# A change to a kernel

A Trainium2 kernel in raw Bass. Each change is traced through the code before it is run; then its result is given, and at the end why.

## The inputs

From the reference program:

~~~python
kernel_name = 'mk_seq_postln_d1_jaxref_r8_5803a8'
~~~

The reference program's inputs, by name, type and shape:

~~~text
L0_attn_x: float32 [16, 512, 128]
L0_attn_wg_w: float32 [128, 128]
L0_attn_wg_b: float32 [128]
L0_attn_wq_w: float32 [128, 128]
L0_attn_wq_b: float32 [128]
L0_attn_wk_w: float32 [128, 128]
L0_attn_wk_b: float32 [128]
L0_attn_wv_w: float32 [128, 128]
L0_attn_wv_b: float32 [128]
L0_attn_out_w: float32 [128, 128]
L0_attn_out_b: float32 [128]
L0_ffn_gate_w: float32 [16, 128]
L0_ffn_Wg: float32 [16, 512, 128]
L0_ffn_Wu: float32 [16, 512, 128]
L0_ffn_Wd: float32 [16, 128, 512]
L0_ffn_Sg: float32 [256, 128]
L0_ffn_Su: float32 [256, 128]
L0_ffn_Sd: float32 [128, 256]
~~~

## The kernel

This version passes the check below. Parts that the changes do not touch are left out, as marked.

~~~python
from contextlib import ExitStack
import numpy as np
import concourse.bass as bass
from concourse import mybir
F32 = mybir.dt.float32
F32R = mybir.dt.float32r
F16 = mybir.dt.float16
U16 = mybir.dt.uint16
I32 = mybir.dt.int32
ACT = mybir.ActivationFunctionType
ALU = mybir.AluOpType
AX = mybir.AxisListType
P = 128
D = 128
HEADS = 16
HD = D // HEADS
NB = 16
SEQ = 512
TPB = SEQ // P
T = NB * SEQ
NT = T // P
E = 16
CAP = 2 * T // E
ST = CAP // P
HALF = CAP // 2
HT = ST // 2
I = 512
IC = I // P
SC = 2
ROW = D + E
NC = NT // 8
LN_EPS = 1e-5
WEIGHTS_AT = (0, 4, 6)
LAG = 2
FT = 8
NG = NT // FT
FG = 4
C_IDENT, C_HEAD, C_SAME, C_PREF, C_UPPER, C_DIFF, C_SEL2, C_SLOT, C_BLK, C_END = np.cumsum(
    [0, P, P, P, P, P, P, HEADS, ST, E]).tolist()
def constants():
    c = np.zeros((P, C_END), np.float32)
    r, q = np.arange(P)[:, None], np.arange(P)[None, :]
    c[:, C_IDENT:C_IDENT + P] = r == q
    c[:, C_HEAD:C_HEAD + P] = r // HD == q // HD
    c[:, C_SAME:C_SAME + P] = r % E == q % E
    c[:, C_PREF:C_PREF + P] = (r % E == q % E) & (r // E < q // E)
    c[:, C_UPPER:C_UPPER + P] = r < q
    c[:, C_DIFF:C_DIFF + P] = (r == q) * 1.0 - (r == q - 1) * 1.0
    c[:, C_SEL2:C_SEL2 + HEADS] = 2.0 * (r // HD == np.arange(HEADS)[None, :])
    c[:, C_SLOT:C_SLOT + ST] = r + P * np.arange(ST)[None, :]
    c[:, C_BLK:C_BLK + E] = r >= 1
    return c
def program(nc, x, xT, wq, wkvg, wo, bcols, brow, bo, consts, iota, gateT, wsgu, wsd, wgu, wd, out):
    with ExitStack() as ctx:
        def sb(name, shape, dt=F32):
            return ctx.enter_context(nc.sbuf_tensor(name, shape, dt))
        def region(name, size):
            whole = sb(name, [P, size])
            def layout():
                at = [0]
                def carve(shape, dt=F32):
                    n = int(np.prod(shape[1:]))
                    assert at[0] + n <= size
                    part = whole[:, at[0]:at[0] + n]
                    at[0] += n
                    if dt != F32:
                        part = part.bitcast(dt)
                    dims = "abcd"[:len(shape) - 1]
                    sizes = dict(zip(dims, shape[1:]))
                    return part.rearrange(f"p ({' '.join(dims)}) -> p {' '.join(dims)}", **sizes)
                return carve
            return layout
        def sem(name):
            return ctx.enter_context(nc.semaphore(name))
        def wait(eng, s, v):
            if not (isinstance(v, int) and v <= 0):
                eng.wait_ge(s, v)
        def wait_apart(eng, s, v):
            wait(eng, s, v)
            if not isinstance(v, int):
                eng.sem_inc(s_apart, 1)
        def landed(i, par, ndma=1):
            return 16 * ndma * (i // 2 + 1) if isinstance(i, int) else (i - par) * (8 * ndma) + 16 * ndma
        def live(b, n=NB):
            return not isinstance(b, int) or 0 <= b < n
        def sweep(eng, step, lag, peel=4, first=0, stop=NB):
            for i in range(first, peel):
                step(i, i % 2)
            with eng.Fori(peel // 2, stop // 2) as j:
                step(j * 2, 0)
                step(j * 2 + 1, 1)
            for i in range(stop, stop + lag):
                step(i, i % 2)
        rows = nc.dram_tensor("rows", [T, ROW], F32, kind="Internal").ap()
        acc = nc.dram_tensor("acc", [T, D], F32, kind="Internal").ap()
# ... lines 96 to 99 left out
        cst = sb("cst", [P, C_END])
        ident = cst[:, C_IDENT:C_IDENT + P]
        headmask = cst[:, C_HEAD:C_HEAD + P]
# ... lines 103 to 105 left out
        headsel2 = cst[:, C_SEL2:C_SEL2 + HEADS]
        slotno = cst[:, C_SLOT:C_SLOT + ST]
        ident16 = sb("ident16", [P, P], F16)
        diff16 = sb("diff16", [P, P], F16)
        iota16 = sb("iota16", [P, CAP], F16)
        wq_s, wo_s = sb("wq_s", [P, D]), sb("wo_s", [P, D])
        wkvg_s = sb("wkvg_s", [P, 3 * D])
        bcol = sb("bcol", [P, 1])
        q1bias, nqbias = sb("q1bias", [P, 1]), sb("nqbias", [P, 1])
        bpair = sb("bpair", [33, 3, TPB * D], F32R)
        onespair = sb("onespair", [33, P], F32R)
        bo_s = sb("bo_s", [P, TPB, D])
        neghalf = sb("neghalf", [P, FT])
        gateT_s = sb("gateT_s", [P, E])
        wsgu_s = sb("wsgu_s", [P, 2, SC * P])
        wsd_s = sb("wsd_s", [P, SC, D])
        work = region("work", 16640)
        at = work()
        xTb = at([P, 2, SEQ])
        xt, xb, x1 = (at([P, 2, TPB, D]) for _ in range(3))
        x1Ts = at([P, 2, SEQ])
        nk, kf, gate = (at([P, 2, TPB, D]) for _ in range(3))
        v1 = at([P, 2, TPB, D + 1])
        nq, qf = at([P, 2, SEQ]), at([P, 2, SEQ])
        kvks = at([P, 2, D + HEADS])
        den, rden = at([P, 2, TPB, HEADS]), at([P, 2, TPB, HEADS])
        y1, y = at([P, 2, TPB, D]), at([P, 2, TPB, D])
        yT = at([P, 2, SEQ])
        bns = at([P, TPB, 6])
        mv = at([P, 2, TPB, 2])
        veps, rstd = at([P, 2, TPB]), at([P, 2, TPB])
        LG = sb("LG", [P, NT, E])
        S = sb("S", [P, 8, NT // 8, E])
        SE = sb("SE", [P, CAP])
# ... lines 140 to 150 left out
        M = sb("M", [P, E, NT])
        G = sb("G", [P, E, NT])
# ... lines 153 to 156 left out
        U = sb("U", [P, CAP], F16)
# ... lines 158 to 161 left out
        at = work()
# ... lines 163 to 169 left out
        eoT = at([P, 2, HALF])
        score = at([P, 2, ST])
        eo = at([P, 2, ST, D])
        at = work()
        fbns, fmv = at([P, FT, 6]), at([P, 2, FT, 2])
        fveps, frstd, fshift = (at([P, 2, FT]) for _ in range(3))
        with nc.sbuf_tensor("X1", [P, NT, D], F32) as X1, nc.sbuf_tensor("X1T", [P, T], F32) as X1T:
            pass
        brow_s = X1T
# ... lines 179 to 182 left out
        bank = [ctx.enter_context(nc.psum_tensor(f"bank{n}", [P, 512], F32)) for n in range(6)]
        wide = ctx.enter_context(nc.psum_tensor("wide", [P, 2, 512], F32))
        psK, psV, psG, psQ, psN, psOT = bank
        psYT, psKB = wide[:, 0, :], wide[:, 1, :]
        ND = D + HEADS
        kb_kv, kb_nd, kb_lg = psKB[:, 0:D + 1], psKB[:, ND:2 * ND], psKB[:, 2 * ND:2 * ND + TPB * E]
        psN3 = psN[:, 0:(TPB - 1) * ND].rearrange("p (t n) -> p t n", n=ND)
        psSG, psSU, psSO, psTOT = bank[0:2], bank[2:4], bank[4], bank[5]
        psX, psGG, psUU = bank[0:2], bank[2:4], bank[4:6]
        psXT = psGG
        s_apart, s_pool0, s_dve0, s_bhi, s_blo, s_qb = (sem(n) for n in ("s_apart", "s_pool0", "s_dve0", "s_bhi", "s_blo", "s_qb"))
        s_wproj, s_wattn, s_wlater, s_iota, s_cast = (sem(n) for n in ("s_wproj", "s_wattn", "s_wlater", "s_iota", "s_cast"))
        s_xT = [sem(f"s_xT{n}") for n in range(2)]
        s_xt = [sem(f"s_xt{n}") for n in range(2)]
        s_kps, s_vps, s_qps, s_gps = (sem(n) for n in ("s_kps", "s_vps", "s_qps", "s_gps"))
        s_nk, s_ek, s_v, s_nq, s_eq, s_gate = (sem(n) for n in ("s_nk", "s_ek", "s_v", "s_nq", "s_eq", "s_gate"))
        s_kf, s_qf, s_xb = sem("s_kf"), sem("s_qf"), sem("s_xb")
        s_kbps, s_kvks, s_ndps = (sem(n) for n in ("s_kbps", "s_kvks", "s_ndps"))
        s_den, s_rden, s_y1, s_y, s_ytps, s_yT = (sem(n) for n in ("s_den", "s_rden", "s_y1", "s_y", "s_ytps", "s_yT"))
        s_ops, s_r, s_bns, s_mv, s_veps, s_rstd, s_ln = (
            sem(n) for n in ("s_ops", "s_r", "s_bns", "s_mv", "s_veps", "s_rstd", "s_ln"))
        s_x1tps, s_x1Ts, s_lgps, s_lg, s_X1, s_X1T = (
            sem(n) for n in ("s_x1tps", "s_x1Ts", "s_lgps", "s_lg", "s_X1", "s_X1T"))
        s_row = [sem(f"s_row{n}") for n in range(2)]
# ... lines 207 to 217 left out
        s_trps, s_xhi, s_xlo, s_whi, s_wlo, s_idxs, s_score, s_eoT, s_backps = (
            sem(n) for n in ("s_trps", "s_xhi", "s_xlo", "s_whi", "s_wlo", "s_idxs", "s_score", "s_eoT", "s_backps"))
        s_ggps, s_uups, s_gg, s_h, s_hhi, s_hlo, s_eops, s_eo = (
            sem(n) for n in ("s_ggps", "s_uups", "s_gg", "s_h", "s_hhi", "s_hlo", "s_eops", "s_eo"))
        s_fin = [sem(f"s_fin{n}") for n in range(FG)]
        s_fbns, s_fmv, s_fveps, s_frstd, s_fshift, s_flast, s_fln, s_out = (
            sem(n) for n in ("s_fbns", "s_fmv", "s_fveps", "s_frstd", "s_fshift", "s_flast", "s_fln", "s_out"))
        NPROJ, NATTN, NLATER = 5, 4, 3
        NPOOL0, NDVE0 = 5, 4
        NTOP, NREST = 14, 16
        SOFT = 5
        SPLIT = NC - 1
        NCOUNT = NTOP + 1 + NREST
        block = ctx.enter_context(nc.Block())
        @block.sync
        def _(sp):
            def attention(i, par):
                if live(i):
                    wait(sp, s_gps, i - 1)
                    sp.dma_start(xTb[:, par, :], xT[bass.ds(i, 1)].rearrange("o p n -> p (o n)")).then_inc(s_xT[par], 16)
                    wait(sp, s_xb, i - 1)
                    sp.dma_start(xt[:, par], x_tok[:, bass.ds(i * TPB, TPB), :]).then_inc(s_xt[par], 16)
                if isinstance(i, int) and i == 0:
                    for dst, src in ((cst[:, :], consts), (bo_s[:, :, :], bo.unsqueeze(1).broadcast_to([P, TPB, D])),
                                     (wo_s[:, :], wo), (gateT_s[:, :], gateT)):
                        sp.dma_start(dst, src).then_inc(s_wattn, 16)
                    for dst, src in ((SE[:, :], iota), (wsgu_s[:, :, :], wsgu), (wsd_s[:, :, :], wsd)):
                        sp.dma_start(dst, src).then_inc(s_wlater, 16)
                if live(i - 2):
                    wait(sp, s_ln, i - 1)
                    sp.dma_start(rows_tok[:, bass.ds((i - 2) * TPB, TPB), 0:D], x1[:, par]).then_inc(s_row[par], 16)
            sp.dma_start(wkvg_s[:, :], wkvg).then_inc(s_wproj, 16)
            sweep(sp, attention, LAG)
            def weights(e, par):
                wait(sp, s_wlo, (e - 1) * 3)
                sp.dma_start(wgu_s[:, par], wgu[bass.ds(e, 1)].rearrange("o p g i -> p (o g) i")).then_inc(s_wt[par], 16)
                sp.dma_start(wd_s[:, par], wd[bass.ds(e, 1)].rearrange("o p c d -> p (o c) d")).then_inc(s_wt[par], 16)
            for par in range(2):
                sp.wait_ge(s_row[par], 16 * (NB // 2))
            for s in (s_X1, s_X1T, s_lgps, s_y, s_yT):
                sp.wait_ge(s, NB)
            for e in range(2):
                weights(e, e)
            sp.wait_ge(s_soft, 2 * SOFT)
            for g in range(8):
                sp.dma_start(rows_tok.rearrange("p (c g) r -> p g c r", g=8)[:, g, :, D:ROW], S[:, g]).then_inc(s_score_rows, 16)
            def shared(i, par):
                b, q = i - 1, 1 - par
                if live(b):
                    wait(sp, s_acc, b + 1)
                    sp.dma_start(acc_tok[:, bass.ds(b * TPB, TPB), :], so[:, q]).then_inc(s_accst[q], 16)
            sweep(sp, shared, 1)
            sweep(sp, weights, 0, first=2)
            for par in range(2):
                sp.wait_ge(s_scat[par], 16 * ST * (E // 2))
            def load(g, k):
                wait(sp, s_fbns, g - FG + 1)
                sp.dma_start(X1[:, bass.ds(g * FT, FT), :], acc_tok[:, bass.ds(g * FT, FT), :]).then_inc(s_fin[k], 16)
            for k in range(FG):
                load(k, k)
            with sp.Fori(1, NG // FG) as j:
                for k in range(FG):
                    load(j * FG + k, k)
            with sp.Fori(0, NG) as g:
                sp.wait_ge(s_fln, g + 1)
                sp.wait_ge(s_flast, g + 1)
                sp.dma_start(out_tok[:, bass.ds(g * FT, FT), :], X1[:, bass.ds(g * FT, FT), :]).then_inc(s_out, 16)
            sp.wait_ge(s_out, 16 * NG)
        @block.gpsimd
        def _(pool):
# ... lines 288 to 294 left out
            def attention(i, par):
                b, q = i - 1, 1 - par
                if live(i):
                    pool.wait_ge(s_xt[par], landed(i, par))
                    wait(pool, s_r, i - 1)
                    pool.tensor_tensor(xb[:, par], xt[:, par], bo_s[:, :, :], ALU.add).then_inc(s_xb, 1)
                if live(i - 2):
                    wait(pool, s_ln, i - 1)
                    pool.tensor_copy(X1[:, bass.ds((i - 2) * TPB, TPB), :], x1[:, par]).then_inc(s_X1, 1)
                if live(b):
                    wait_apart(pool, s_mv, b + 1)
                    pool.tensor_scalar(veps[:, q], mv[:, q, :, 1], LN_EPS, None, ALU.add).then_inc(s_veps, 1)
                    wait(pool, s_veps, b + 1)
                    pool.tensor_tensor(rstd[:, q], veps[:, q], neghalf[:, 0:TPB], ALU.pow).then_inc(s_rstd, 1)
            sweep(pool, attention, LAG)
            def shared(i, par):
                b, q = i - 1, 1 - par
                if live(i):
                    for c in range(SC):
                        wait(pool, s_suc, i * SC + c + 1)
                        wait(pool, s_sops, i - 1)
                        pool.tensor_tensor(hs[:, par, c], sgg[:, c], suc[:, c], ALU.mult).then_inc(s_hs, 1)
                if live(b):
                    wait(pool, s_so, b + 1)
                    pool.tensor_tensor(so[:, q], so[:, q], X1[:, bass.ds(b * TPB, TPB), :], ALU.add).then_inc(s_acc, 1)
# ... lines 320 to 323 left out
            def routed(i, par):
                b, d, q = i - 4, i - 1, 1 - par
                if live(b):
                    if isinstance(b, int) and b == 0:
                        for n in range(2):
                            pool.wait_ge(s_accst[n], 16 * (NB // 2))
                    if not (isinstance(b, int) and b == 0):
                        wait_apart(pool, s_scat[q], landed(b - 1, q, ST))
                    for h in range(2):
                        wait_apart(pool, s_eo, b * 2 + h + 1)
                        for a in range(h * HT, h * HT + HT):
                            pool.indirect_dma_start(out=acc[:, :],
                                                    out_offset=bass.IndirectOffsetOnAxis(ap=idxs[:, par, a:a + 1], axis=0),
                                                    in_=eo[:, par, a, :], in_offset=None, compute_op=ALU.add
                                                    ).then_inc(s_scat[par], 16)
                if live(d):
                    wait(pool, s_trps, (d - 1) * 2)
                    wait(pool, s_score, d - 1)
                    wait_apart(pool, s_idx, d + 1)
                    for a in range(ST):
                        pool.indirect_dma_start(out=xg[:, q, a, :], out_offset=None, in_=rows[:, :],
                                                in_offset=bass.IndirectOffsetOnAxis(ap=idx[:, q, a:a + 1], axis=0)
                                                ).then_inc(s_gath[q][a // HT], 16)
            sweep(pool, routed, 4, 6)
            def final(g, p):
                wait(pool, s_flast, g - 1)
                wait(pool, s_fln, g - 1)
                wait_apart(pool, s_fmv, g + 1)
                pool.tensor_scalar(fveps[:, p], fmv[:, p, :, 1], LN_EPS, None, ALU.add).then_inc(s_fveps, 1)
                wait(pool, s_fveps, g + 1)
                pool.tensor_tensor(frstd[:, p], fveps[:, p], neghalf[:, :], ALU.pow).then_inc(s_frstd, 1)
            for g in range(2):
                final(g, g)
            with pool.Fori(1, NG // 2) as j:
                final(j * 2, 0)
                final(j * 2 + 1, 1)
        @block.scalar
        def _(act):
            for row in (0, 32):
                act.dma_start(brow_s[row:row + 1, 0:3 * TPB * D], brow).then_inc(s_wproj, 16)
            act.dma_start(bcol[:, :], bcols).then_inc(s_wproj, 16)
            act.dma_start(wq_s[:, :], wq).then_inc(s_wproj, 16)
            act.wait_ge(s_wproj, 16 * NPROJ)
            act.wait_ge(s_dve0, NDVE0)
            act.wait_ge(s_pool0, NPOOL0)
            for n in range(3):
                for row in (0, 32):
                    act.activation(bpair[row:row + 1, n, :], brow_s[row:row + 1, n * TPB * D:(n + 1) * TPB * D], ACT.Copy).then_inc(s_bhi, 1)
            act.wait_ge(s_qb, 2)
            def attention(i, par):
                b, q = i - 1, 1 - par
                if live(i):
                    wait(act, s_kps, i + 1)
                    wait(act, s_kf, i - 1)
                    act.activation(nk[:, par], psK[:, :].rearrange("p (t d) -> p t d", d=D), ACT.Relu, scale=-1.0).then_inc(s_nk, 1)
                    wait(act, s_nk, i + 1)
                    act.activation(nk[:, par], nk[:, par], ACT.Exp, scale=-1.0).then_inc(s_ek, 1)
                    wait(act, s_vps, i + 1)
                    wait(act, s_kbps, i - 1)
                    act.activation(v1[:, par, :, 0:D], psV[:, :].rearrange("p (t d) -> p t d", d=D), ACT.Copy).then_inc(s_v, 1)
                if live(i):
                    wait(act, s_qps, i + 1)
                    wait(act, s_qf, i - 1)
                    act.activation(nq[:, par], psQ[:, :], ACT.Relu, bias=nqbias[:, :], scale=-1.0).then_inc(s_nq, 1)
                    wait(act, s_nq, i + 1)
                    act.activation(nq[:, par], nq[:, par], ACT.Exp, scale=-1.0).then_inc(s_eq, 1)
                if live(i):
                    wait(act, s_gps, i + 1)
                    wait(act, s_y, i - 1)
                    act.activation(gate[:, par], psG[:, :].rearrange("p (t d) -> p t d", d=D), ACT.Tanh, scale=0.5).then_inc(s_gate, 1)
                if live(b):
                    wait(act, s_ytps, b + 1)
                    wait(act, s_ops, b - 1)
                    act.activation(yT[:, q], psYT, ACT.Copy).then_inc(s_yT, 1)
                if live(i - 2):
                    wait(act, s_x1tps, i - 1)
                    wait(act, s_lgps, i - 3)
                    wait(act, s_X1T, i - 3)
                    act.activation(x1Ts[:, par], psOT[:, :], ACT.Copy).then_inc(s_x1Ts, 1)
                if isinstance(i, int) and i == NB:
                    act.wait_ge(s_wlater, 16 * NLATER)
                    act.activation(iota16[:, :], SE[:, :], ACT.Copy).then_inc(s_iota, 1)
                    act.wait_ge(s_soft, 2)
                    act.activation(LG[:, 0:8 * SPLIT, :], LG[:, 0:8 * SPLIT, :], ACT.Exp).then_inc(s_exp, 1)
                if live(i - 2):
                    wait(act, s_lgps, i - 1)
                    act.activation(LG[:, bass.ds((i - 2) * TPB, TPB), :], kb_lg.rearrange("p (t e) -> p t e", e=E),
                                   ACT.Copy).then_inc(s_lg, 1)
                    act.activation(X1T[:, bass.ds((i - 2) * SEQ, SEQ)], x1Ts[:, par], ACT.Copy).then_inc(s_X1T, 1)
# ... lines 413 to 434 left out
            def routed(i, par):
                b, c = i - 3, i - 2
                def high(k):
                    wait(act, s_h, b * 2 * IC + k + 1)
                    wait(act, s_eops, b * 2 - 1 + k // IC)
                    act.activation(hTh[:, k % IC, k // IC * HALF:(k // IC + 1) * HALF], hraw[:, k % 2], ACT.Copy).then_inc(s_hhi, 1)
                for k in range(2 * IC):
                    if live(b):
                        wait(act, s_ggps, b * 2 * IC + k + 1)
                        wait(act, s_h, b * 2 * IC + k - 1)
                        act.activation(gg[:, k % 2], psGG[k % 2][:, :], ACT.Gelu).then_inc(s_gg, 1)
                        if k:
                            high(k - 1)
                    if live(c) and k in WEIGHTS_AT:
                        n = WEIGHTS_AT.index(k)
                        act.wait_ge(s_wt[par], landed(c, par, 2))
                        wait(act, s_eops, (c - 1) * 2)
                        if n < 2:
                            act.activation(wguh[:, par, n, :], wgu_s[:, par, n, :], ACT.Copy).then_inc(s_whi, 1)
                        else:
                            act.activation(wdh[:, par], wd_s[:, par], ACT.Copy).then_inc(s_whi, 1)
                if live(b):
                    high(2 * IC - 1)
                for h in range(2):
                    if live(b):
                        wait(act, s_eops, b * 2 + h + 1)
                        wait(act, s_backps, b * 2 - 1 + h)
                        act.activation(eoT[:, h], psX[h][:, :], ACT.Copy).then_inc(s_eoT, 1)
                    if live(c):
                        wait(act, s_trps, c * 2 + h + 1)
                        wait(act, s_uups, (c - 1) * 2 * IC + (h + 1) * IC)
                        act.activation(xgTh[:, h * HALF:(h + 1) * HALF], psXT[h][:, :], ACT.Copy).then_inc(s_xhi, 1)
            act.wait_ge(s_acc, NB)
            sweep(act, routed, 3, 6)
            def final(g, p):
                wait(act, s_fshift, g + 1)
                for a in range(FT - 1):
                    v = X1[:, bass.ds(g * FT + a, 1), :].rearrange("p o d -> p (o d)")
                    last = act.activation(v, v, ACT.Identity, bias=fshift[:, p, a:a + 1], scale=frstd[:, p, a:a + 1])
                last.then_inc(s_fln, 1)
# ... lines 475 to 478 left out
        def _(dve):
            dve.memset(bpair[:, :, :].bitcast(F32), 0.0).then_inc(s_dve0, 1)
            dve.memset(onespair[:, :].bitcast(F32), 0.0).then_inc(s_dve0, 1)
            dve.wait_ge(s_dve0, 2)
            for row in (0, 32):
                dve.memset(onespair[row:row + 1, :].bitcast(F32), 1.0).then_inc(s_dve0, 1)
            dve.wait_ge(s_wproj, 16 * NPROJ)
            dve.tensor_scalar(q1bias[:, :], bcol[:, :], 1.0, None, ALU.add).then_inc(s_qb, 1)
            dve.tensor_scalar(nqbias[:, :], bcol[:, :], -1.0, None, ALU.mult).then_inc(s_qb, 1)
            for n in range(3):
                dve.wait_ge(s_bhi, 2 * n + 2)
                low = bpair[32:33, n, :]
                dve.tensor_tensor(low, brow_s[32:33, n * TPB * D:(n + 1) * TPB * D], low.bitcast(F32), ALU.subtract).then_inc(s_blo, 1)
            dve.wait_ge(s_qb, 2)
            def less_maximum(c0, c1, n):
                some = slice(8 * c0, 8 * c1)
                dve.wait_ge(s_lg, 8 * c1 // TPB)
                dve.tensor_reduce(stat[:, 0, some], LG[:, some, :], AX.X, ALU.max).then_inc(s_soft, 1)
                dve.wait_ge(s_soft, n + 1)
                dve.tensor_tensor(LG[:, some, :], LG[:, some, :], stat[:, 0, some].unsqueeze(2).broadcast_to([P, 8 * (c1 - c0), E]),
                                  ALU.subtract).then_inc(s_soft, 1)
            def inverse_sum(c0, c1, n):
                some = slice(8 * c0, 8 * c1)
                dve.wait_ge(s_exp, n // SOFT + 1)
                dve.tensor_reduce(stat[:, 1, some], LG[:, some, :], AX.X, ALU.add).then_inc(s_soft, 1)
                dve.wait_ge(s_soft, n + 3)
                dve.reciprocal(stat[:, 2, some], stat[:, 1, some]).then_inc(s_soft, 1)
            def scores(c0, c1, n):
                dve.wait_ge(s_soft, n + 4)
                for g in range(8):
                    tiles = slice(8 * c0 + g, 8 * c1, 8)
                    last = dve.tensor_tensor(S[:, g, c0:c1], LG[:, tiles, :], stat[:, 2, tiles].unsqueeze(2).broadcast_to([P, c1 - c0, E]), ALU.mult)
                last.then_inc(s_soft, 1)
            def attention(i, par):
# ... lines 513 to 515 left out
                if live(b):
                    wait(dve, s_ndps, b + 1)
                    dve.tensor_scalar(den[:, q, 0:TPB - 1], psN3[:, :, D:ND], 2e-6, None, ALU.add)
                    dve.tensor_scalar(den[:, q, TPB - 1], kb_nd[:, D:ND], 2e-6, None, ALU.add).then_inc(s_den, 1)
                    wait(dve, s_den, b + 1)
                    dve.reciprocal(rden[:, q], den[:, q]).then_inc(s_rden, 1)
# ... lines 522 to 529 left out
                    wait(dve, s_ytps, b - 1)
                    dve.scalar_tensor_tensor(y[:, q], gate[:, q], 1.0, y1[:, q], ALU.add, ALU.mult).then_inc(s_y, 1)
                if live(i - 2):
                    wait(dve, s_rstd, i - 1)
# ... lines 534 to 540 left out
                if live(i):
                    wait(dve, s_ek, i + 1)
                    wait(dve, s_kbps, i - 1)
                    dve.scalar_tensor_tensor(kf[:, par], psK[:, :].rearrange("p (t d) -> p t d", d=D), 1.0, nk[:, par],
                                             ALU.add, ALU.max).then_inc(s_kf, 1)
                    wait(dve, s_eq, i + 1)
                    wait(dve, s_ndps, i - 1)
                    dve.scalar_tensor_tensor(qf[:, par], psQ[:, :], q1bias[:, :], nq[:, par], ALU.add, ALU.max).then_inc(s_qf, 1)
                    if isinstance(i, int) and i == 0:
                        dve.wait_ge(s_wattn, 16 * NATTN)
                    wait(dve, s_kbps, i + 1)
                    wait(dve, s_ndps, i - 1)
                    dve.tensor_tensor(kvks[:, par, 0:D], kb_kv[:, 0:D], headmask, ALU.mult)
                    dve.tensor_scalar(kvks[:, par, D:ND], headsel2, kb_kv[:, D:D + 1], None, ALU.mult).then_inc(s_kvks, 1)
                if live(b):
                    wait(dve, s_ops, b + 1)
                    wait(dve, s_xb, b + 1)
                    if not (isinstance(b, int) and b < 2):
                        dve.wait_ge(s_row[q], landed(b - 2, q))
                    wait(dve, s_X1, b - 1)
                    wait(dve, s_x1tps, b - 1)
                    dve.tensor_tensor(x1[:, q], psOT[:, :].rearrange("p (t d) -> p t d", t=TPB), xb[:, q], ALU.add).then_inc(s_r, 1)
                    wait(dve, s_r, b + 1)
                    wait(dve, s_mv, b)
# ... lines 565 to 573 left out
            less_maximum(SPLIT, NC, SOFT)
            dve.tensor_copy(ident16[:, :], ident).then_inc(s_cast, 1)
            dve.tensor_copy(diff16[:, :], cst[:, C_DIFF:C_DIFF + P]).then_inc(s_cast, 1)
            inverse_sum(SPLIT, NC, SOFT)
            scores(SPLIT, NC, SOFT)
# ... lines 579 to 587 left out
            def search(bits, n, k, par):
                q = 1 - par
                wait(dve, s_cand, n - 1)
                dve.tensor_scalar(junk[:, :], bits[:, :], cand[:, :], None, ALU.is_ge, ALU.add, accum_out=cnt[:, :]).then_inc(s_cnt, 1)
                dve.tensor_scalar(bit[:, q:q + 1], bit[:, par:par + 1], 0.5, None, ALU.mult).then_inc(s_bit, 1)
                dve.wait_ge(s_tot, k)
                dve.tensor_scalar(step[:, :], psTOT[:, 0:1], quota[:, :], bit[:, par:par + 1], ALU.is_ge, ALU.mult).then_inc(s_step, 1)
                dve.wait_ge(s_bit, n + 2 * (1 + (bits is rest)))
                dve.wait_ge(s_step, n)
                dve.scalar_tensor_tensor(cand[:, :], step[:, :], bit[:, q:q + 1], cand[:, :], ALU.subtract, ALU.add).then_inc(s_cand, 1)
            for n in (1, 2):
                search(top, n, n, (n - 1) % 2)
# ... lines 600 to 654 left out
            def first_slots(e):
                wait_apart(dve, s_cps, e)
                dve.tensor_scalar(U[:, :], iota16[:, :], off[:, bass.ds(e, 1)], None, ALU.is_ge).then_inc(s_U, 1)
# ... lines 658 to 665 left out
                def weights_low(n):
                    wait(dve, s_whi, c * 3 + n + 1)
                    if n < 2:
                        dve.tensor_tensor(wgul[:, par, n, :], wgu_s[:, par, n, :], wguh[:, par, n, :].bitcast(F32),
                                          ALU.subtract).then_inc(s_wlo, 1)
                    else:
                        dve.tensor_tensor(wdl[:, par], wd_s[:, par], wdh[:, par].bitcast(F32), ALU.subtract).then_inc(s_wlo, 1)
                def low(k):
                    part = slice(k // IC * HALF, (k // IC + 1) * HALF)
                    wait(dve, s_hhi, b * 2 * IC + k + 1)
                    dve.tensor_tensor(hTl[:, k % IC, part], hraw[:, k % 2], hTh[:, k % IC, part].bitcast(F32),
                                      ALU.subtract).then_inc(s_hlo, 1)
# ... lines 678 to 737 left out
            def shared_product(i, par):
                dve.wait_ge(s_hs, i * SC)
                for c in range(SC):
                    dve.wait_ge(s_suc, i * SC + c + 1)
                    dve.wait_ge(s_sops, i - 1)
                    dve.tensor_tensor(hs[:, par, c], sgg[:, c], suc[:, c], ALU.mult).then_inc(s_hs, 1)
            def shared_sum(b, q):
                dve.wait_ge(s_so, b + 1)
                dve.wait_ge(s_acc, b)
                dve.tensor_tensor(so[:, q], so[:, q], X1[:, b * TPB:(b + 1) * TPB, :], ALU.add).then_inc(s_acc, 1)
            routed(0, 0)
            shared_product(NB - 1, 1)
# ... lines 750 to 753 left out
            def final(g, k):
                p = k % 2
                dve.wait_ge(s_fin[k], 16 * (g // FG + 1) if isinstance(g, int) else (g - k) * 4 + 16)
                wait(dve, s_fmv, g)
                for a in range(FT):
                    last = dve.bn_stats(fbns[:, a, :], X1[:, bass.ds(g * FT + a, 1), :].rearrange("p o d -> p (o d)"))
                last.then_inc(s_fbns, 1)
                wait(dve, s_flast, g - 1)
                wait_apart(dve, s_fbns, g + 1)
                for a in range(FT):
                    last = dve.bn_aggr(fmv[:, p, a, :], fbns[:, a, :])
                last.then_inc(s_fmv, 1)
            def shift(g, k):
                p = k % 2
                wait(dve, s_frstd, g + 1)
                wait(dve, s_fln, g - 1)
                dve.scalar_tensor_tensor(fshift[:, p], fmv[:, p, :, 0], -1.0, frstd[:, p], ALU.mult, ALU.mult).then_inc(s_fshift, 1)
                v = X1[:, bass.ds(g * FT + FT - 1, 1), :].rearrange("p o d -> p (o d)")
                dve.tensor_scalar(v, v, fmv[:, p, FT - 1, 0:1], frstd[:, p, FT - 1:FT], ALU.subtract, ALU.mult).then_inc(s_flast, 1)
            for k in range(FG):
                final(k, k)
# ... lines 775 to 780 left out
            shift(NG - 1, FG - 1)
        @block.tensor
        def _(pe):
            pe.wait_ge(s_wproj, 16 * NPROJ)
            pe.wait_ge(s_dve0, NDVE0)
            pe.wait_ge(s_pool0, NPOOL0)
            def project(ps, i, par, n):
                if isinstance(i, int) and i == 0:
                    pe.wait_ge(s_blo, n + 1)
                pe.matmul(ps[:, :], onespair[:, :], bpair[:, n, :], start=True, stop=False)
                for a in range(TPB):
                    last = pe.matmul(ps[:, a * D:(a + 1) * D], xTb[:, par, a * P:(a + 1) * P], wkvg_s[:, n * D:(n + 1) * D],
                                     start=False, stop=(a == TPB - 1))
                return last
            def attention(i, par):
                b, q = i - 1, 1 - par
                if live(i):
                    pe.wait_ge(s_xT[par], landed(i, par))
                    wait(pe, s_kf, i)
                    project(psK, i, par, 0).then_inc(s_kps, 1)
                    wait(pe, s_v, i)
                    project(psV, i, par, 1).then_inc(s_vps, 1)
                    wait(pe, s_qf, i)
                    pe.matmul(psQ[:, :], wq_s[:, :], xTb[:, par], start=True, stop=True).then_inc(s_qps, 1)
                    wait(pe, s_gate, i)
                    project(psG, i, par, 2).then_inc(s_gps, 1)
                if isinstance(i, int) and i == 1:
                    pe.wait_ge(s_wattn, 16 * NATTN)
                if live(b):
                    wait(pe, s_y, b + 1)
                    wait(pe, s_yT, b)
                    for a in range(TPB):
                        last = pe.transpose(psYT[:, a * P:(a + 1) * P], y[:, q, a, :], ident)
                    last.then_inc(s_ytps, 1)
                if live(i - 2):
                    wait(pe, s_ln, i - 1)
                    wait(pe, s_r, i - 1)
                    for a in range(TPB):
                        last = pe.transpose(psOT[:, a * P:(a + 1) * P], x1[:, par, a, :], ident)
                    last.then_inc(s_x1tps, 1)
                if live(i):
                    wait(pe, s_kf, i + 1)
                    wait(pe, s_v, i + 1)
                    wait(pe, s_y1, i)
                    wait(pe, s_lg, i - 2)
                    for a in range(TPB):
                        last = pe.matmul(kb_kv, kf[:, par, a, :], v1[:, par, a, :], start=(a == 0), stop=(a == TPB - 1))
                    last.then_inc(s_kbps, 1)
                if live(b):
                    wait(pe, s_yT, b + 1)
                    wait(pe, s_x1Ts, b)
                    for a in range(TPB):
                        last = pe.matmul(psOT[:, a * D:(a + 1) * D], yT[:, q, a * P:(a + 1) * P], wo_s[:, :], start=True, stop=True)
                    last.then_inc(s_ops, 1)
                if live(i - 2):
                    wait(pe, s_x1Ts, i - 1)
                    wait(pe, s_kvks, min(i + 1, NB) if isinstance(i, int) else i + 1)
                    for a in range(TPB):
                        last = pe.matmul(kb_lg[:, a * E:(a + 1) * E], x1Ts[:, par, a * P:(a + 1) * P], gateT_s[:, :], start=True, stop=True)
                    last.then_inc(s_lgps, 1)
                if live(i):
                    wait(pe, s_kvks, i + 1)
                    wait(pe, s_qf, i + 1)
                    for a in range(TPB):
                        nd = psN3[:, a, :] if a < TPB - 1 else kb_nd
                        if a == TPB - 1:
                            wait(pe, s_lg, i - 1)
                        last = pe.matmul(nd, qf[:, par, a * P:(a + 1) * P], kvks[:, par], start=True, stop=True)
                    last.then_inc(s_ndps, 1)
            def count(n):
                wait(pe, s_cnt, n)
                pe.matmul(psTOT[:, 0:1], same_expert, cnt[:, :], start=True, stop=True).then_inc(s_tot, 1)
            COUNTS = 3
            def shared(i, par, counts=COUNTS, middle=None):
                b, q = i - 1, 1 - par
                def between(n):
                    if n <= counts:
                        count((i - 1) * COUNTS + n)
# ... lines 859 to 878 left out
            def turn_scores():
                pe.wait_ge(s_soft, 2 * SOFT)
                for g in range(8):
                    last = pe.transpose(wide[:, g // 4, g % 4 * P:(g % 4 + 1) * P], S[:, g].rearrange("p c e -> p (c e)"), ident)
                last.then_inc(s_sT, 1)
            def tie_sums():
                pe.wait_ge(s_pick, 2)
                pe.matmul(psTOT[:, 0:1], same_expert, tiecnt[:, 0:1], start=True, stop=True)
                pe.matmul(psTOT[:, 1:2], earlier_run, tiecnt[:, 1:2], start=True, stop=True).then_inc(s_pickps, 1)
            def turn_selection():
                pe.wait_ge(s_pick, 7)
                pe.wait_ge(s_cast, 2)
                for g in range(8):
                    last = pe.transpose(psTOT[:, :].bitcast(F16)[:, g * P:(g + 1) * P], sel[:, g * P:(g + 1) * P], ident16[:, :])
                last.then_inc(s_pickps, 1)
            def earlier_partitions():
                pe.wait_ge(s_pick, 11)
                pe.matmul(psTOT[:, 0:E], upper, nsel[:, :], start=True, stop=True).then_inc(s_pickps, 1)
            def differences():
                pe.wait_ge(s_pick, 15)
                pe.wait_ge(s_SE, 1)
                for h in range(2):
                    last = pe.matmul(wide[:, h, :], diff16[:, :], C16[:, h * 8:h * 8 + 8, :].rearrange("p e t -> p (e t)"), start=True, stop=True)
                last.then_inc(s_pickps, 1)
            def slots(i):
                if isinstance(i, int) and i == 0:
                    pe.wait_ge(s_pick, 16)
                wait(pe, s_U, i + 1)
                wait(pe, s_idx, i)
                for a in range(ST):
                    last = pe.matmul(wide[:, a // HT, a % HT * (NT + 1):(a % HT + 1) * (NT + 1)], U[:, a * P:(a + 1) * P],
                                     tab[:, bass.ds(i, 1), :].rearrange("p o t -> p (o t)"), start=True, stop=True)
                last.then_inc(s_cps, 1)
            sweep(pe, attention, 0)
            for s in (s_kf, s_v, s_gate, s_qf):
                pe.wait_ge(s, NB)
            pe.wait_ge(s_wlater, 16 * NLATER)
            shared(0, 0, 0)
            attention(NB, 0)
# ... lines 918 to 936 left out
                pe.wait_ge(s, NB * n)
            pe.wait_ge(s_pick, 16)
            def product(ps, lhs, rhs, first, last):
                pe.matmul(ps, lhs[0], rhs[0], start=first, stop=False)
                pe.matmul(ps, lhs[0], rhs[1], start=False, stop=False)
                return pe.matmul(ps, lhs[1], rhs[0], start=False, stop=last)
            def routed(i, par):
                b, c, q = i - 3, i - 2, 1 - par
                if live(i) and not (isinstance(i, int) and i < 2):
                    slots(i)
                if live(b):
                    wait(pe, s_wlo, b * 3 + 3)
                    for h in range(2):
                        part = slice(h * HALF, (h + 1) * HALF)
                        if h == 0:
                            wait(pe, s_xlo, b * 2 + 1)
                        for m in range(IC):
                            k = h * IC + m
                            if k == 1:
                                wait(pe, s_xlo, b * 2 + 2)
                            chunk = slice(m * P, (m + 1) * P)
                            wait(pe, s_gg, b * 2 * IC + k - 1)
                            wait(pe, s_h, b * 2 * IC + k - 1)
                            x2 = (xgTh[:, part], xgTl[:, part])
                            product(psGG[k % 2][:, :], (wguh[:, q, 0, chunk], wgul[:, q, 0, chunk]), x2, True, True).then_inc(s_ggps, 1)
                            product(psUU[k % 2][:, :], (wguh[:, q, 1, chunk], wgul[:, q, 1, chunk]), x2, True, True).then_inc(s_uups, 1)
                for h in range(2):
                    if live(b):
                        wait(pe, s_hlo, b * 2 * IC + (h + 1) * IC)
                        wait(pe, s_eo, b * 2 - 1 + h)
                        part = slice(h * HALF, (h + 1) * HALF)
                        for m in range(IC):
                            last = product(psX[h][:, :], (wdh[:, q, m, :], wdl[:, q, m, :]), (hTh[:, m, part], hTl[:, m, part]),
                                           m == 0, m == IC - 1)
                        last.then_inc(s_eops, 1)
                    if live(c):
                        pe.wait_ge(s_gath[par][h], landed(c, par, HT))
                        wait(pe, s_gg, (c - 1) * 2 * IC + 2 * IC - 1 + h)
                        for a in range(HT):
                            last = pe.transpose(psXT[h][:, a * P:(a + 1) * P], xg[:, par, h * HT + a, 0:D], ident)
                        last.then_inc(s_trps, 1)
                if live(b):
                    for h in range(2):
                        wait(pe, s_eoT, b * 2 + h + 1)
                        for a in range(HT):
                            last = pe.transpose(psX[h][:, a * P:(a + 1) * P], eoT[:, h, a * P:(a + 1) * P], ident)
                        last.then_inc(s_backps, 1)
            sweep(pe, routed, 3, 6)
def kernel(**inputs):
    import concourse.bacc as bacc
    from concourse.bass_utils import run_bass_kernel_spmd
    g = {k: np.ascontiguousarray(v) for k, v in inputs.items()}
    arrays = {
        "x": g["L0_attn_x"],
        "xT": g["L0_attn_x"].transpose(0, 2, 1),
        "wq": g["L0_attn_wq_w"],
        "wkvg": np.concatenate([g["L0_attn_wk_w"], g["L0_attn_wv_w"], g["L0_attn_wg_w"]], axis=1),
        "wo": g["L0_attn_out_w"],
        "bcols": g["L0_attn_wq_b"][:, None],
        "brow": np.tile(np.stack([g["L0_attn_wk_b"], g["L0_attn_wv_b"], g["L0_attn_wg_b"]]), (1, TPB)).reshape(1, -1),
        "bo": np.broadcast_to(g["L0_attn_out_b"][None, :], (P, D)),
        "consts": constants(),
        "iota": np.broadcast_to(np.arange(CAP, dtype=np.float32)[None, :], (P, CAP)),
        "gateT": g["L0_ffn_gate_w"].T,
        "wsgu": np.stack([g["L0_ffn_Sg"].T, g["L0_ffn_Su"].T], axis=1),
        "wsd": g["L0_ffn_Sd"].T.reshape(SC, P, D).transpose(1, 0, 2),
        "wgu": np.stack([g["L0_ffn_Wg"].transpose(0, 2, 1), g["L0_ffn_Wu"].transpose(0, 2, 1)], axis=2),
        "wd": g["L0_ffn_Wd"].transpose(0, 2, 1).reshape(E, IC, P, D).transpose(0, 2, 1, 3),
    }
    arrays = {f"in_{n}": np.ascontiguousarray(a) for n, a in arrays.items()}
    nc = bacc.Bacc("TRN2", target_bir_lowering=False, num_devices=1)
    args = [nc.dram_tensor(n, a.shape, mybir.dt.from_np(a.dtype), kind="ExternalInput").ap() for n, a in arrays.items()]
    args.append(nc.dram_tensor("out", (NB, SEQ, D), F32, kind="ExternalOutput").ap())
    program(nc, *args)
    r = run_bass_kernel_spmd(nc, [arrays], core_ids=[0])
    return r.results[0]["out"]
~~~

## The check

Each version is built for the chip and then run in the instruction-level simulator with its race detector on. The run must end, and the outputs must be finite and agree with the reference within bounds. A version can fail by a data race, a semaphore race, a deadlock, NaN or inf, wrong values, a read of memory that it has not written, or a refusal by the build. The simulator fills memory that was never written with NaN and refuses most reads of bytes that still belong to an earlier tile. The race detector takes semaphore waits and drains, with what follows from them, as order. Queue order serves between TensorE's matmuls and transposes, except in the row-tile case below; on another engine it does not order a compute instruction's write after an earlier compute instruction's read, whatever the distance. It also counts as data races, when nothing orders them, two engines on one PSUM bank and 32-partition quadrant, reads included; two matmuls from different row tiles of one tiling mode into one bank and quadrant; and two Pool instructions in which different Q7 cores both read or both write the same 16 partitions, the cores being counted from each operand's start partition. A wait on an engine's compute instruction covers its earlier compute instructions. Most reads of SBUF or PSUM bytes last written under another tensor's name are refused, padding included.

## Change 1, to the kernel above

~~~diff
--- before.py
+++ after.py
@@ -50,7 +50,7 @@
     c[:, C_SLOT:C_SLOT + ST] = r + P * np.arange(ST)[None, :]
     c[:, C_BLK:C_BLK + E] = r >= 1
     return c
-def program(nc, x, xT, wq, wkvg, wo, bcols, brow, bo, consts, iota, gateT, wsgu, wsd, wgu, wd, out):
+def program(nc, x, xT, wq, wkvg, wo, bcols, brow, bv, bo, consts, iota, gateT, wsgu, wsd, wgu, wd, out):
     with ExitStack() as ctx:
         def sb(name, shape, dt=F32):
             return ctx.enter_context(nc.sbuf_tensor(name, shape, dt))
@@ -112,8 +112,9 @@
         wkvg_s = sb("wkvg_s", [P, 3 * D])
         bcol = sb("bcol", [P, 1])
         q1bias, nqbias = sb("q1bias", [P, 1]), sb("nqbias", [P, 1])
-        bpair = sb("bpair", [33, 3, TPB * D], F32R)
+        bpair = sb("bpair", [33, 2, TPB * D], F32R)
         onespair = sb("onespair", [33, P], F32R)
+        bv_s = sb("bv_s", [P, D])
         bo_s = sb("bo_s", [P, TPB, D])
         neghalf = sb("neghalf", [P, FT])
         gateT_s = sb("gateT_s", [P, E])
@@ -127,6 +128,7 @@
         nk, kf, gate = (at([P, 2, TPB, D]) for _ in range(3))
         v1 = at([P, 2, TPB, D + 1])
         nq, qf = at([P, 2, SEQ]), at([P, 2, SEQ])
+        kvh = at([P, D])
         kvks = at([P, 2, D + HEADS])
         den, rden = at([P, 2, TPB, HEADS]), at([P, 2, TPB, HEADS])
         y1, y = at([P, 2, TPB, D]), at([P, 2, TPB, D])
@@ -191,13 +193,13 @@
         psX, psGG, psUU = bank[0:2], bank[2:4], bank[4:6]
         psXT = psGG
         s_apart, s_pool0, s_dve0, s_bhi, s_blo, s_qb = (sem(n) for n in ("s_apart", "s_pool0", "s_dve0", "s_bhi", "s_blo", "s_qb"))
-        s_wproj, s_wattn, s_wlater, s_iota, s_cast = (sem(n) for n in ("s_wproj", "s_wattn", "s_wlater", "s_iota", "s_cast"))
+        s_wbias, s_wproj, s_wattn, s_wlater, s_iota, s_cast = (sem(n) for n in ("s_wbias", "s_wproj", "s_wattn", "s_wlater", "s_iota", "s_cast"))
         s_xT = [sem(f"s_xT{n}") for n in range(2)]
         s_xt = [sem(f"s_xt{n}") for n in range(2)]
         s_kps, s_vps, s_qps, s_gps = (sem(n) for n in ("s_kps", "s_vps", "s_qps", "s_gps"))
         s_nk, s_ek, s_v, s_nq, s_eq, s_gate = (sem(n) for n in ("s_nk", "s_ek", "s_v", "s_nq", "s_eq", "s_gate"))
         s_kf, s_qf, s_xb = sem("s_kf"), sem("s_qf"), sem("s_xb")
-        s_kbps, s_kvks, s_ndps = (sem(n) for n in ("s_kbps", "s_kvks", "s_ndps"))
+        s_kbps, s_kvh, s_bv, s_kvks, s_ndps = (sem(n) for n in ("s_kbps", "s_kvh", "s_bv", "s_kvks", "s_ndps"))
         s_den, s_rden, s_y1, s_y, s_ytps, s_yT = (sem(n) for n in ("s_den", "s_rden", "s_y1", "s_y", "s_ytps", "s_yT"))
         s_ops, s_r, s_bns, s_mv, s_veps, s_rstd, s_ln = (
             sem(n) for n in ("s_ops", "s_r", "s_bns", "s_mv", "s_veps", "s_rstd", "s_ln"))
@@ -222,7 +224,7 @@
         s_fin = [sem(f"s_fin{n}") for n in range(FG)]
         s_fbns, s_fmv, s_fveps, s_frstd, s_fshift, s_flast, s_fln, s_out = (
             sem(n) for n in ("s_fbns", "s_fmv", "s_fveps", "s_frstd", "s_fshift", "s_flast", "s_fln", "s_out"))
-        NPROJ, NATTN, NLATER = 5, 4, 3
+        NPROJ, NATTN, NLATER = 3, 5, 3
         NPOOL0, NDVE0 = 5, 4
         NTOP, NREST = 14, 16
         SOFT = 5
@@ -238,7 +240,7 @@
                     wait(sp, s_xb, i - 1)
                     sp.dma_start(xt[:, par], x_tok[:, bass.ds(i * TPB, TPB), :]).then_inc(s_xt[par], 16)
                 if isinstance(i, int) and i == 0:
-                    for dst, src in ((cst[:, :], consts), (bo_s[:, :, :], bo.unsqueeze(1).broadcast_to([P, TPB, D])),
+                    for dst, src in ((cst[:, :], consts), (bv_s[:, :], bv), (bo_s[:, :, :], bo.unsqueeze(1).broadcast_to([P, TPB, D])),
                                      (wo_s[:, :], wo), (gateT_s[:, :], gateT)):
                         sp.dma_start(dst, src).then_inc(s_wattn, 16)
                     for dst, src in ((SE[:, :], iota), (wsgu_s[:, :, :], wsgu), (wsd_s[:, :, :], wsd)):
@@ -360,13 +362,13 @@
         @block.scalar
         def _(act):
             for row in (0, 32):
-                act.dma_start(brow_s[row:row + 1, 0:3 * TPB * D], brow).then_inc(s_wproj, 16)
+                act.dma_start(brow_s[row:row + 1, 0:2 * TPB * D], brow).then_inc(s_wbias, 16)
             act.dma_start(bcol[:, :], bcols).then_inc(s_wproj, 16)
             act.dma_start(wq_s[:, :], wq).then_inc(s_wproj, 16)
-            act.wait_ge(s_wproj, 16 * NPROJ)
+            act.wait_ge(s_wbias, 16 * 2)
             act.wait_ge(s_dve0, NDVE0)
             act.wait_ge(s_pool0, NPOOL0)
-            for n in range(3):
+            for n in range(2):
                 for row in (0, 32):
                     act.activation(bpair[row:row + 1, n, :], brow_s[row:row + 1, n * TPB * D:(n + 1) * TPB * D], ACT.Copy).then_inc(s_bhi, 1)
             act.wait_ge(s_qb, 2)
@@ -482,13 +484,13 @@
             dve.wait_ge(s_dve0, 2)
             for row in (0, 32):
                 dve.memset(onespair[row:row + 1, :].bitcast(F32), 1.0).then_inc(s_dve0, 1)
+            for n in range(2):
+                dve.wait_ge(s_bhi, 2 * n + 2)
+                low = bpair[32:33, n, :]
+                dve.tensor_tensor(low, brow_s[32:33, n * TPB * D:(n + 1) * TPB * D], low.bitcast(F32), ALU.subtract).then_inc(s_blo, 1)
             dve.wait_ge(s_wproj, 16 * NPROJ)
             dve.tensor_scalar(q1bias[:, :], bcol[:, :], 1.0, None, ALU.add).then_inc(s_qb, 1)
             dve.tensor_scalar(nqbias[:, :], bcol[:, :], -1.0, None, ALU.mult).then_inc(s_qb, 1)
-            for n in range(3):
-                dve.wait_ge(s_bhi, 2 * n + 2)
-                low = bpair[32:33, n, :]
-                dve.tensor_tensor(low, brow_s[32:33, n * TPB * D:(n + 1) * TPB * D], low.bitcast(F32), ALU.subtract).then_inc(s_blo, 1)
             dve.wait_ge(s_qb, 2)
             def less_maximum(c0, c1, n):
                 some = slice(8 * c0, 8 * c1)
@@ -548,10 +550,15 @@
                     dve.scalar_tensor_tensor(qf[:, par], psQ[:, :], q1bias[:, :], nq[:, par], ALU.add, ALU.max).then_inc(s_qf, 1)
                     if isinstance(i, int) and i == 0:
                         dve.wait_ge(s_wattn, 16 * NATTN)
+                        dve.tensor_tensor(bv_s[:, :], bv_s[:, :], headmask, ALU.mult).then_inc(s_bv, 1)
                     wait(dve, s_kbps, i + 1)
                     wait(dve, s_ndps, i - 1)
-                    dve.tensor_tensor(kvks[:, par, 0:D], kb_kv[:, 0:D], headmask, ALU.mult)
-                    dve.tensor_scalar(kvks[:, par, D:ND], headsel2, kb_kv[:, D:D + 1], None, ALU.mult).then_inc(s_kvks, 1)
+                    wait(dve, s_kvks, i)
+                    dve.tensor_tensor(kvh[:, :], kb_kv[:, 0:D], headmask, ALU.mult).then_inc(s_kvh, 1)
+                    dve.tensor_scalar(kvks[:, par, D:ND], headsel2, kb_kv[:, D:D + 1], None, ALU.mult)
+                    dve.wait_ge(s_bv, 1)
+                    wait(dve, s_kvh, i + 1)
+                    dve.scalar_tensor_tensor(kvks[:, par, 0:D], bv_s[:, :], kb_kv[:, D:D + 1], kvh[:, :], ALU.mult, ALU.add).then_inc(s_kvks, 1)
                 if live(b):
                     wait(dve, s_ops, b + 1)
                     wait(dve, s_xb, b + 1)
@@ -784,26 +791,27 @@
             pe.wait_ge(s_wproj, 16 * NPROJ)
             pe.wait_ge(s_dve0, NDVE0)
             pe.wait_ge(s_pool0, NPOOL0)
-            def project(ps, i, par, n):
-                if isinstance(i, int) and i == 0:
-                    pe.wait_ge(s_blo, n + 1)
-                pe.matmul(ps[:, :], onespair[:, :], bpair[:, n, :], start=True, stop=False)
+            def project(ps, i, par, n, bias=None):
+                if bias is not None:
+                    if isinstance(i, int) and i == 0:
+                        pe.wait_ge(s_blo, bias + 1)
+                    pe.matmul(ps[:, :], onespair[:, :], bpair[:, bias, :], start=True, stop=False)
                 for a in range(TPB):
                     last = pe.matmul(ps[:, a * D:(a + 1) * D], xTb[:, par, a * P:(a + 1) * P], wkvg_s[:, n * D:(n + 1) * D],
-                                     start=False, stop=(a == TPB - 1))
+                                     start=(bias is None), stop=(bias is None or a == TPB - 1))
                 return last
             def attention(i, par):
                 b, q = i - 1, 1 - par
                 if live(i):
                     pe.wait_ge(s_xT[par], landed(i, par))
                     wait(pe, s_kf, i)
-                    project(psK, i, par, 0).then_inc(s_kps, 1)
+                    project(psK, i, par, 0, 0).then_inc(s_kps, 1)
                     wait(pe, s_v, i)
                     project(psV, i, par, 1).then_inc(s_vps, 1)
                     wait(pe, s_qf, i)
                     pe.matmul(psQ[:, :], wq_s[:, :], xTb[:, par], start=True, stop=True).then_inc(s_qps, 1)
                     wait(pe, s_gate, i)
-                    project(psG, i, par, 2).then_inc(s_gps, 1)
+                    project(psG, i, par, 2, 1).then_inc(s_gps, 1)
                 if isinstance(i, int) and i == 1:
                     pe.wait_ge(s_wattn, 16 * NATTN)
                 if live(b):
@@ -940,6 +948,11 @@
                 pe.matmul(ps, lhs[0], rhs[0], start=first, stop=False)
                 pe.matmul(ps, lhs[0], rhs[1], start=False, stop=False)
                 return pe.matmul(ps, lhs[1], rhs[0], start=False, stop=last)
+            def turn_back(b, h):
+                wait(pe, s_eoT, b * 2 + h + 1)
+                for a in range(HT):
+                    last = pe.transpose(psX[h][:, a * P:(a + 1) * P], eoT[:, h, a * P:(a + 1) * P], ident)
+                last.then_inc(s_backps, 1)
             def routed(i, par):
                 b, c, q = i - 3, i - 2, 1 - par
                 if live(i) and not (isinstance(i, int) and i < 2):
@@ -975,12 +988,11 @@
                         for a in range(HT):
                             last = pe.transpose(psXT[h][:, a * P:(a + 1) * P], xg[:, par, h * HT + a, 0:D], ident)
                         last.then_inc(s_trps, 1)
-                if live(b):
+                    else:
+                        turn_back(b, h)
+                if live(b) and live(c):
                     for h in range(2):
-                        wait(pe, s_eoT, b * 2 + h + 1)
-                        for a in range(HT):
-                            last = pe.transpose(psX[h][:, a * P:(a + 1) * P], eoT[:, h, a * P:(a + 1) * P], ident)
-                        last.then_inc(s_backps, 1)
+                        turn_back(b, h)
             sweep(pe, routed, 3, 6)
 def kernel(**inputs):
     import concourse.bacc as bacc
@@ -993,7 +1005,8 @@
         "wkvg": np.concatenate([g["L0_attn_wk_w"], g["L0_attn_wv_w"], g["L0_attn_wg_w"]], axis=1),
         "wo": g["L0_attn_out_w"],
         "bcols": g["L0_attn_wq_b"][:, None],
-        "brow": np.tile(np.stack([g["L0_attn_wk_b"], g["L0_attn_wv_b"], g["L0_attn_wg_b"]]), (1, TPB)).reshape(1, -1),
+        "brow": np.tile(np.stack([g["L0_attn_wk_b"], g["L0_attn_wg_b"]]), (1, TPB)).reshape(1, -1),
+        "bv": np.broadcast_to(g["L0_attn_wv_b"][None, :], (P, D)),
         "bo": np.broadcast_to(g["L0_attn_out_b"][None, :], (P, D)),
         "consts": constants(),
         "iota": np.broadcast_to(np.arange(CAP, dtype=np.float32)[None, :], (P, CAP)),
~~~

### Trace

1. The hunks in diff order.
   - Signature: `bv` goes between `brow` and `bo`.
   - `bpair` shrinks to two rows of biases, and `bv_s` [P, D] is new.
   - `kvh` [P, D] is carved from `work` before `kvks`.
   - New semaphores are `s_wbias`, `s_kvh` and `s_bv`.
   - `NPROJ` goes 5 to 3 and `NATTN` goes 4 to 5.
   - SP loads `bv_s` on `s_wattn`.
   - ACT loads a shorter `brow_s` on `s_wbias` and casts two rows.
   - DVE forms `bpair` lows before `q1bias`.
   - DVE builds `kvks` through `kvh` and `bv_s`.
   - PE `project` takes an optional bias; V has none.
   - PE `turn_back(b, h)` writes `psX[h]` and increments `s_backps`. It is called from an `else` in the h loop and from a guarded tail.
   - Host: `brow` holds K and G, and `bv` is added.

2. Host and DMA counts. The dict order brow, bv, bo matches the signature. `brow` is (1, 2*4*128) = (1, 1024), matching `brow_s[row:row + 1, 0:2 * TPB * D]`. `s_wproj` is raised by wkvg, bcol and wq, three DMAs, so 48 is the full sum. `s_wattn` is raised by cst, bv_s, bo_s, wo_s and gateT, five DMAs, 80. `s_wbias` has two DMAs and a wait for 32. Every wait asks for the full total.

3. Space in `work`, in floats, for the attention layout: 1024 + 3072 + 1024 + 3072 + 1032 + 2048 = 11272. With kvh 128 it is 11400, kvks 288 gives 11688, den/rden 256 gives 11944, y1/y 2048 gives 13992, yT 1024 gives 15016, and bns, mv, veps and rstd 56 give 15072. This is below 16640. Outside it, bpair loses 2048 bytes per partition and `bv_s` adds 512.

4. Bias start-up. Can DVE and ACT block each other? DVE waits `s_bhi` at 2 and 4. ACT needs `s_wbias` 32, `s_dve0` 4 (all issued by DVE before its wait) and `s_pool0` 5, from left-out pool lines. ACT then waits `s_qb` 2, which DVE gives after the lows. No cycle appears in the printed lines. PE waits `s_blo` 1 for K and 2 for G, and both `bpair` indices, 0 and 1, exist. ACT's later X1T write over `brow_s` follows `s_qb` 2, hence follows the DVE lows.

5. V projection. Four matmuls into disjoint 128-column pieces of `psV` all use start=True. The Trainium skill on PSUM says that `first_mm` clears bits, not data, over the bank. None of the four accumulates, so earlier columns stay. Overwriting waits `s_v` at i. This holds.

6. Algebra of the V bias. kf^T(v + bv) equals kf^T v + ksum * bv, and column D of `kb_kv` carries ksum, given a ones column in `v1` whose fill is left out. `headmask` multiplies both terms, once in `kvh` and once in `bv_s`. The formula (bv_s * ksum) + kvh is right. The operands are two SBUF tensors both from partition 0 with one PSUM pointer scalar, which breaks no stated rule.

7. Is `kvh`, a single buffer, safe? At i=0 the write has no earlier reader. `wait(dve, s_kvh, 1)` precedes the read, and that read raises `s_kvks` to 1. At i=1 `wait(dve, s_kvks, 1)` precedes the rewrite. At i=8 the waits are `s_kvks` 8 and `s_kvh` 9, and at i=15 they are 15 and 16. `bv_s` is multiplied in place after `s_wattn` 80, and `s_bv` 1 is waited for. PE's `wait(pe, s_ndps...)` counterpart is DVE's `wait(dve, s_ndps, i - 1)`, still ahead of all `kvks[:, par]` writes.

8. PSUM bank of `kb_kv`. The last DVE read is now the one that raises `s_kvks`. PE writes `kb_lg` after `wait(pe, s_kvks, min(i + 1, NB) ...)` and `kb_nd` after `wait(pe, s_kvks, i + 1)`. The next `kb_kv` write waits for `s_kf` at i+1, a DVE instruction later than the previous block's reads. The new third read is covered.

9. `turn_back` at the end of the sweep. `sweep(pe, routed, 3, 6)` runs i = 0..5, then the loop from 6, then 16, 17, 18. At i=18, b=15 and c=16, so `live(c)` is false. For h=0 PE issues the products, `s_eops` 31, then `turn_back(15, 0)` waits `s_eoT` 31. ACT needs `s_eops` 31 and `s_backps` 29 for that copy, so there is no cycle. For h=1 the same happens with 32. The tail is skipped by `live(b) and live(c)`. This end is sound.

10. `turn_back` at the start. Where else is `live(c)` false? At i=0, b=-3 and c=-2; at i=1, b=-2 and c=-1. The line is `else:` / `turn_back(b, h)` with no test of `live(b)`. The old code ran these transposes only under `if live(b):`. So at i=0 and i=1 PE calls `turn_back(-3, 0)`, `(-3, 1)`, `(-2, 0)` and `(-2, 1)`. The wait value b*2+h+1 is -5, -4, -3, -2, and the helper `wait` drops any int at or below 0. Four groups of transposes run unguarded, reading `eoT` bytes that ACT has not yet produced and writing `psX[0]` and `psX[1]`. Each ends with `last.then_inc(s_backps, 1)`, so `s_backps` is 4 before block 0 is turned.

11. Effect of the surplus on ACT. `wait(act, s_backps, b * 2 - 1 + h)` is now met too soon. ACT also waits `s_eops` at b*2+h+1, and PE issued that increment after block b-1's turns, so `eoT` stays ordered by that wait.

12. Effect on the reader of the turned `psX`. PE's wait `wait(pe, s_eo, b * 2 - 1 + h)` before rewriting `psX[h]`, and Pool's scatter of `eo` after `s_eo`, show that some engine empties `psX[h]` into `eo` and raises `s_eo`. The printed ACT and Pool routed code does not do it. The consumer is in the left-out DVE part of routed, so its exact wait value is not visible. `s_backps` is the only semaphore PE raises for that turn. A count of b*2+h+1 in the original scheme would be 1 for block 0, h=0, and is already met by 4. In a middle trip, b=6, h=0 needs 13, while 12 real turns plus 4 extra already give 16 before that turn. The count would therefore run two blocks ahead throughout.

13. What then overlaps? For block 0, DVE, once its `low` work is done, would read `psX[0]` with `s_backps` no longer holding it back. PE waits only `s_hlo` 4 before the `eops` products into the same bank, ACT reads the bank after `s_eops`, and PE then writes the turned data there. No wait orders DVE's read against those, and `s_backps` can no longer do so. The Trainium skill on PSUM makes two engines on one bank and quadrant a collision, reads included. Wrong `eo` values would follow as well.

14. Could the stray read fail earlier as unwritten memory? `eoT` lies in `work`, with its offset left out. `work` is one tensor, and the attention layout wrote floats below 15072, so the printed lines do not prove unwritten bytes. NaN remains possible only if `eoT` falls in bytes not yet filled.

15. Weighing. The V-bias rewrite holds in every printed count. The fault is the missing `live(b)` test on the `else` branch: four extra `s_backps` increments at i=0 and 1 on every schedule. The forecast is that the first failure is an unordered access to `psX`, a PSUM race between PE or ACT and the reader of the turned block. Wrong values, or a refused read of `eoT`, rank behind it.

Verdict before the run: it fails with a data race (chance of passing: 4 in 100).

### Result

The version failed with a data race.

~~~text
PsumBankConflict: PSUM bank conflict (core 0): DVE READ(bank0) and the earlier PE WRITE(bank0) both use PSUM bank 0, partitions 0-31, and nothing orders them: the earlier instruction is PE instruction #1008 and engine DVE is only synchronized with PE instructions through #1004.
Prior Instruction I-4435 :  PE Matmult out=[dt.float32@bank0_set+384:[[512, 128], [1, 128]]] in=[dt.float32@cst_set:[[808, 128], [1, 128]], dt.float32@work_set+12928:[[16640, 128], [1, 128]]] start_tensor_calc=True stop_tensor_calc=True is_transpose=True tile_size=(128, 128) tile_position=(0, 0)  update:S[s_backps]++1
Current Instruction I-2724 : DVE TensorTensor wait:S[s_backps]>=1 out=[dt.float32@work_set+13584:[[16640, 128], [1, 512]]] in=[dt.float32@bank0_set:[[512, 128], [1, 512]], dt.float32@work_set+13568:[[16640, 128], [1, 4], [0, 128]]] op=AluOpType.mult  update:S[s_eo]++1
~~~

## Trying a fix

Steps 10, 12 and 13 found this fault. DVE's `S[s_backps]>=1`, reading bank 0 into `eo`, is met by a stray increment, so PE #1008, likely block 0's real h=0 turn, stays unordered beyond #1004. The repair must give the `else` its `live(b)` test.

~~~diff
--- before.py
+++ after.py
@@ -989,5 +989,5 @@
                             last = pe.transpose(psXT[h][:, a * P:(a + 1) * P], xg[:, par, h * HT + a, 0:D], ident)
                         last.then_inc(s_trps, 1)
-                    else:
+                    elif live(b):
                         turn_back(b, h)
                 if live(b) and live(c):
~~~

At i = 0 and 1 neither branch now runs, and at i = 2 `live(c)` holds while the tail skips b = -1. The early turn remains only at i = 18, for block 15. `s_backps` then counts 1 to 32, one per real turn, as the readers expect. The risk left is a second fault in the final trip or after the routed part, hidden by this stop; the printed waits at i = 18 show no cycle, so it weighs little. Chance of passing: 93 in 100.

The patched version passed the check.

The run confirms the forecast: with `elif live(b):` the check passes, so no second fault was hidden behind the first. The patch cures the fault and gives up nothing of the change; the early turn at i=18 stays. No other printed place has the slip. The cause's "likely block 0's real h=0 turn" remains a reading of the message, partly over left-out DVE lines; the patched version was not run on a chip.

## Why change 1 failed

The deciding rule comes from the check: two engines on one PSUM bank and quadrant need an order, reads included. Before the change `if live(b):` kept each increment of `s_backps` paired with one real turn, so the count meant finished data.

A chip would be harmed. The wait really is met early, so DVE can read `psX` before the turned data is there. Where the two accesses also meet in time, the collision that step 13 names gives wrong read data and an error status.

The trace in hindsight. The forecast was right. Step 10 decided it. Steps 12 and 13 inferred the DVE reader from left-out lines; the message confirms it, with a wait value of 1.

Step 7 is false in "PE's `wait(pe, s_ndps...)`": printed PE code only raises `s_ndps`, and DVE and PE order the reuse through `wait(dve, s_ndps, i - 1)`.

Step 13 claims too much in "No wait orders DVE's read against those": DVE is ordered through #1004, and if #1008 belongs to block 0's real turn, the `eops` products into `psX[0]` come before that point in PE's order, so only the turned write is shown unordered.

Step 14's doubt is narrowed: `eoT` starts at 12544 and ends at 13568, inside `y1` and `y` (11944 to 13992), and the run met no unwritten read before the conflict. The V-bias rewrite of steps 5 to 8 also stands in the patched version.

To carry over. When a guarded block in a software pipeline is split into an `else` branch of another stage's test, evaluate both guards at the first trips as well as the last, and count the semaphore increments made before the first live block.
